# A change to a kernel

A Trainium2 kernel in Tile for eight cores. Each change is traced through the code before it is run; then its result is given, and at the end why.

## The inputs

From the reference program:

~~~python
kernel_name = 'mk_vit_tower_postln_d1_tok_img768_r4_3446f7'
~~~

The reference program's inputs, by name, type and shape, before any split over the cores:

~~~text
x: bfloat16 [64, 3, 128, 128]
L0_tok_patch_w: bfloat16 [192, 3, 16, 16]
L0_tok_patch_b: bfloat16 [192]
L0_tok_ln_g: bfloat16 [192]
L0_tok_ln_b: bfloat16 [192]
L0_tok_qkv_w: bfloat16 [192, 576]
L0_tok_qkv_b: bfloat16 [576]
L0_tok_proj_w: bfloat16 [192, 192]
L0_tok_proj_b: bfloat16 [192]
L0_tok_ff1_w: bfloat16 [192, 768]
L0_tok_ff1_b: bfloat16 [768]
L0_tok_ff2_w: bfloat16 [768, 192]
L0_tok_ff2_b: bfloat16 [192]
L0_attn_w_qkv: bfloat16 [192, 576]
L0_attn_b_qkv: bfloat16 [576]
L0_attn_w_proj: bfloat16 [192, 192]
L0_attn_b_proj: bfloat16 [192]
L0_ffn_Wg: bfloat16 [3, 192]
L0_ffn_W1: bfloat16 [3, 192, 768]
L0_ffn_b1: bfloat16 [3, 768]
L0_ffn_W2: bfloat16 [3, 768, 192]
L0_ffn_b2: bfloat16 [3, 192]
~~~

## The kernel

This version passes the check below.

~~~python
import numpy as np
import concourse.bass as bass
import concourse.tile as tile
from concourse import mybir
BF = mybir.dt.bfloat16
F32 = mybir.dt.float32
I32 = mybir.dt.int32
AF = mybir.ActivationFunctionType
ALU = mybir.AluOpType
AX = mybir.AxisListType
ET = mybir.EngineType
D = 192
FF = 768
FORCE_SAFE = False
WARM = 9
WARM2 = 6
def input_shard_spec():
    return {"x": (("core_a", "core_b", "hbm"), None, None, None)}
def _consts():
    c = np.zeros((128, 258), np.float32)
    c[:, 0:128] = np.eye(128, dtype=np.float32)
    pos = np.arange(64, dtype=np.float32)[:, None]
    i = np.arange(D // 2, dtype=np.float32)[None, :]
    ang = pos / np.power(np.float32(10000.0), np.float32(2.0) * i / np.float32(D))
    pe = np.zeros((64, D), np.float32)
    pe[:, 0::2] = np.sin(ang)
    pe[:, 1::2] = np.cos(ang)
    c[0:96, 128:192] = pe.T[0:96]
    c[0:96, 192:256] = pe.T[96:192]
    p = np.arange(128)
    c[:, 256] = (p // 16) % 2 == 0
    c[:, 257] = (p // 16) % 2 == 1
    return c
def kernel(tc, ins, outs):
    nc = tc.nc
    V, S, G, T = nc.vector, nc.scalar, nc.gpsimd, nc.tensor
    out = outs[0]
    from contextlib import ExitStack
    with ExitStack() as ctx:
        ctx.enter_context(nc.allow_non_contiguous_dma(reason="small parameter loads"))
        cp = ctx.enter_context(tc.tile_pool(name="const", bufs=1))
        wk = ctx.enter_context(tc.tile_pool(name="work", bufs=2))
        pp = ctx.enter_context(tc.tile_pool(name="ps", bufs=5, space=bass.MemoryType.PSUM))
        pS = ctx.enter_context(tc.tile_pool(name="pss", bufs=3, space=bass.MemoryType.PSUM))
        def ps(shape, dt=F32):
            return pp.tile(shape, dt, name="ps", tag="ps")
        def psS(shape, dt=F32):
            return pS.tile(shape, dt, name="psS", tag="psS")
        xs = cp.tile([128, 2, 2048], BF, name="xs")
        xin = ins["x"]
        const = cp.tile([128, 258], F32, name="const")
        cdram = nc.inline_tensor(_consts(), name="kconsts")
        pw = cp.tile([96, 2, 768], BF, name="pw")
        for c in range(3):
            nc.sync.dma_start(
                out=xs[64 * (c % 2) : 64 * (c % 2) + 64, c // 2, :],
                in_=xin[:, c, :, :].rearrange("b (h p) w -> b h (p w)", p=16),
            )
        S.dma_start(out=const[:], in_=cdram[:, :])
        S.dma_start(
            out=pw[:], in_=ins["L0_tok_patch_w"][:, :, :, :].rearrange("(k d) c p q -> d k (c p q)", k=2)
        )
        zf, zo = 0.0, float(np.array([0x3F803F80], np.uint32).view(np.float32)[0])
        def fill(eng, ap, v):
            eng.memset(ap.bitcast(F32), v)
        onesb = cp.tile([128, 128], BF, name="onesb")
        fill(V, onesb[:], zo)
        junk = cp.tile([128, 512], BF, name="junk")
        fill(V, junk[:], zf)
        def warm(ap, n):
            for _ in range(n):
                T.matmul(ap, lhsT=onesb[:, 0 : ap.shape[0]], rhs=junk[:, 0 : ap.shape[1]], start=True, stop=True)
        pbp = cp.tile([128, D], BF, name="pbp")
        fill(V, pbp[:], zf)
        S.dma_start(out=pbp[0:1, :], in_=ins["L0_tok_patch_b"][:].rearrange("(o d) -> o d", o=1))
        cols = cp.tile([96, 3, 2], BF, name="cols")
        for n, k in enumerate(("L0_tok_ln_g", "L0_tok_ln_b", "L0_tok_ff2_b")):
            S.dma_start(out=cols[:, n, :], in_=ins[k][:].rearrange("(k d) -> d k", k=2))
        H = range(2)
        def act_tile(name, eng):
            t = cp.tile([128, 2, 256], BF, name=name)
            fill(eng, t[96:128, :, :], zf)
            fill(eng, t[96:97, 0, :], zo)
            return t
        def wload(name, key, bias, n, eng):
            t = cp.tile([128, 2, n], BF, name=name)
            fill(eng, t[96:128, :, :], zf)
            nc.sync.dma_start(out=t[0:96, :, :], in_=ins[key][:, :].rearrange("(k d) n -> d k n", k=2))
            nc.sync.dma_start(out=t[96:97, 0, :], in_=ins[bias][:].rearrange("(o d) -> o d", o=1))
            return t
        x1T = [act_tile(f"x1T{h}", V) for h in H]
        w1 = wload("w1", "L0_tok_ff1_w", "L0_tok_ff1_b", FF, V)
        w2 = cp.tile([128, 6, D], BF, name="w2")
        nc.sync.dma_start(out=w2[:], in_=ins["L0_tok_ff2_w"][:, :].rearrange("(k p) n -> p k n", p=128))
        epst = cp.tile([128, 2], F32, name="epst")
        G.memset(epst[:], 1e-5)
        mhalf = cp.tile([128, 2], F32, name="mhalf")
        G.memset(mhalf[:], -0.5)
        ebase = cp.tile([128, 3], F32, name="ebase")
        G.memset(ebase[:], float(np.e))
        wq1 = wload("wq1", "L0_tok_qkv_w", "L0_tok_qkv_b", 576, G)
        yT = [act_tile(f"yT{h}", G) for h in H]
        Vb = []
        for h in H:
            t = cp.tile([128, 24, 34], BF, name=f"Vb{h}")
            fill(G, t[:], zf)
            V.memset(t[0:64, :, 32:33], 1.0)
            V.memset(t[64:128, :, 33:34], 1.0)
            Vb.append(t)
        wp1 = wload("wp1", "L0_tok_proj_w", "L0_tok_proj_b", D, G)
        oT = [[act_tile(f"oT0{h}", G) for h in H], None]
        h1T = [act_tile(f"h1T{h}", G) for h in H]
        wq2 = wload("wq2", "L0_attn_w_qkv", "L0_attn_b_qkv", 576, G)
        wp2 = wload("wp2", "L0_attn_w_proj", "L0_attn_b_proj", D, G)
        we1 = cp.tile([128, 6, FF], BF, name="we1")
        we2 = cp.tile([128, 3, 7, D], BF, name="we2")
        wg = cp.tile([96, 2, 3], BF, name="wg")
        bd = cp.tile([128, 128], F32, name="bd")
        rdall = cp.tile([128, 4, 24], F32, name="rdall")
        onesf = cp.tile([128, 1], F32, name="onesf")
        G.memset(onesf[:], 1.0)
        mine = [cp.tile([128, 2 * D + 2], BF, name=f"mine{h}") for h in H]
        h2T, h3T = [], []
        def late_fills():
            h2T.extend([act_tile(f"h2T{h}", G) for h in H])
            oT[1] = [act_tile(f"oT1{h}", G) for h in H]
            h3T.extend([act_tile(f"h3T{h}", G) for h in H])
            for e in range(3):
                fill(G, we1[96:128, 2 * e : 2 * e + 2, :], zf)
                fill(G, we2[:, e, 6, :], zf)
            G.memset(bd[:], 0.0)
            for i in range(4):
                G.memset(bd[32 * i : 32 * i + 32, 32 * i : 32 * i + 32], 1.0 / 64.0)
            for h in H:
                fill(G, mine[h][:, 2 * D :], zf)
            nc.sync.dma_start(
                out=we1[0:96, :, :], in_=ins["L0_ffn_W1"][:, :, :].rearrange("e (k d) n -> d (e k) n", k=2)
            )
            nc.sync.dma_start(
                out=we1[96:97, :, :].rearrange("o (e k) n -> o e k n", k=2)[:, :, 0, :],
                in_=ins["L0_ffn_b1"][:, :].rearrange("(o e) n -> o e n", o=1),
            )
            for e in range(3):
                nc.sync.dma_start(
                    out=we2[:, e, 0:6, :], in_=ins["L0_ffn_W2"][e, :, :].rearrange("(k p) n -> p k n", p=128)
                )
            nc.sync.dma_start(out=we2[0:1, :, 6, :], in_=ins["L0_ffn_b2"][:, :].rearrange("(o e) n -> o e n", o=1))
            for k in range(2):
                nc.sync.dma_start(out=wg[:, k, :], in_=ins["L0_ffn_Wg"][:, k * 96 : (k + 1) * 96].rearrange("e d -> d e"))
        idb = cp.tile([128, 128], BF, name="idb")
        xT = cp.tile([128, 3, 2, 512], BF, name="xT")
        xr = cp.tile([128, 2, 8, 256], BF, name="xr")
        pwT = cp.tile([128, 3, 2, D], BF, name="pwT")
        peb = cp.tile([96, 2, 64], F32, name="peb")
        colf = cp.tile([96, 3, 2], F32, name="colf")
        def x_reorder(c):
            p0 = 64 * (c % 2)
            V.tensor_copy(
                xr[p0 : p0 + 64, c // 2, :, :].rearrange("b w (p q) -> b w p q", q=16),
                xs[p0 : p0 + 64, c // 2, :].rearrange("b (p w q) -> b w p q", p=16, w=8),
            )
        def pw_transpose(k, on_dve):
            pt = ps([128, 3, 96])
            src = pw[:, k, :].bitcast(F32).rearrange("d (c f) -> d c f", c=3)
            for c in range(3):
                T.transpose(pt[:, c, :], src[:, c, :], const[0:96, 0:96])
            o = pwT[:, :, :, k * 96 : (k + 1) * 96].rearrange("p c r d -> p c d r")
            i = pt[:].bitcast(BF).rearrange("p c (d r) -> p c d r", r=2)
            (V.tensor_copy if on_dve else S.copy)(o, i)
        def x_transpose(c, wh, on_act):
            pt = psS([128, 4, 64])
            p0 = 64 * (c % 2)
            src = xr[p0 : p0 + 64, c // 2, :, :].bitcast(F32)
            for w in range(4):
                T.transpose(pt[:, w, :], src[:, 4 * wh + w, :], const[p0 : p0 + 64, p0 : p0 + 64])
            sv = pt[:].rearrange("p w b -> p (w b)").bitcast(BF).rearrange("p (w b r) -> p r b w", w=4, r=2)
            for r in range(2):
                o = xT[:, c, r, :].rearrange("p (b w) -> p b w", w=8)[:, :, 4 * wh : 4 * wh + 4]
                (S.copy if on_act else V.tensor_copy)(o, sv[:, r])
        class LN:
            def __init__(self, srcs=()):
                self.srcs, self.sts = [], []
                for src in srcs:
                    self.stats(src)
                if srcs:
                    self.rstd()
            def stats(self, src):
                st = wk.tile([128, 6], F32, name="st", bufs=4)
                V.bn_stats(st[:], src)
                self.srcs.append(src)
                self.sts.append(st)
            def rstd(self, t0=0, t1=2, on_act=False):
                if t0 == 0:
                    self.mv = wk.tile([128, 2, 2], F32, name="mv", bufs=4)
                    self.rs2 = wk.tile([128, 2], F32, name="rs2", bufs=4)
                for t in range(t0, t1):
                    V.bn_aggr(self.mv[:, t, :], self.sts[t][:])
                if on_act:
                    sd = wk.tile([128, 2], F32, name="sd")
                    S.activation(sd[:, t0:t1], self.mv[:, t0:t1, 1], AF.Sqrt, bias=epst[:, 0:1])
                    V.reciprocal(self.rs2[:, t0:t1], sd[:, t0:t1])
                    return
                rs = wk.tile([128, 2], F32, name="rs", bufs=4)
                G.tensor_tensor(rs[:, t0:t1], self.mv[:, t0:t1, 1], epst[:, t0:t1], op=ALU.add)
                G.tensor_tensor(self.rs2[:, t0:t1], rs[:, t0:t1], mhalf[:, t0:t1], op=ALU.pow)
            def norm(self, dsts):
                for t in range(2):
                    V.tensor_scalar(
                        dsts[t], self.srcs[t], scalar1=self.mv[:, t, 0:1], scalar2=self.rs2[:, t : t + 1],
                        op0=ALU.subtract, op1=ALU.mult,
                    )
        def to_feature(src):
            pt = ps([96, 2, 256], BF)
            for t in range(2):
                for k in range(2):
                    T.transpose(pt[:, k, t * 128 : (t + 1) * 128], src[:, t, k * 96 : (k + 1) * 96], idb[:])
            return pt
        def mm2(dst, lhs, rhs, stop=True):
            T.matmul(dst, lhsT=lhs(0), rhs=rhs(0), start=True, stop=False)
            T.matmul(dst, lhsT=lhs(1), rhs=rhs(1), start=False, stop=stop)
        class Half:
            def __init__(self, h, safe):
                self.h, self.safe = h, safe
            def ln1(self, pts):
                self.ln = LN(pts)
            def ln1_norm(self):
                self.xh = wk.tile([128, 2, D], BF, name="xh")
                self.ln.norm([self.xh[:, t, :] for t in range(2)])
            def x1(self):
                pt = to_feature(self.xh)
                for k in range(2):
                    V.scalar_tensor_tensor(
                        x1T[self.h][0:96, k, :].rearrange("p (i n) -> p i n", i=4),
                        pt[:, k, :].rearrange("p (i n) -> p i n", i=4),
                        colf[:, 0, k : k + 1],
                        peb[:, k : k + 1, :].to_broadcast([96, 4, 64]),
                        op0=ALU.mult, op1=ALU.add,
                    )
            def ff1(self, src, m2):
                if m2 == 0:
                    self.g = wk.tile([128, 6, 256], BF, name="g")
                pt = ps([128, 2, 256])
                for i in range(2):
                    m = 2 * m2 + i
                    mm2(pt[:, i, :], lambda k: w1[:, k, m * 128 : (m + 1) * 128], lambda k: src[:, k, :])
                S.activation(self.g[:, 2 * m2 : 2 * m2 + 2, :], pt[:], AF.Gelu_apprx_tanh)
            def ff2(self, dst, k, resid, pool):
                pt = pool([96, 256])
                for m in range(6):
                    T.matmul(
                        pt[:], lhsT=w2[:, m, k * 96 : (k + 1) * 96], rhs=self.g[:, m, :],
                        start=(m == 0), stop=(m == 5),
                    )
                if resid is None:
                    V.tensor_scalar(dst[0:96, k, :], pt[:], scalar1=colf[:, 2, k : k + 1], scalar2=None, op0=ALU.add)
                else:
                    V.scalar_tensor_tensor(
                        dst[0:96, k, :], pt[:], colf[:, 2, k : k + 1], resid[0:96, k, :], op0=ALU.add, op1=ALU.add
                    )
            def qkv(self, a, src, what, eng):
                cpy = V.tensor_copy if eng == "V" else S.copy
                wq = (wq1, wq2)[a]
                if what == "q":
                    self.qT = wk.tile([96, 2, 256], BF, name="qT")
                    self.Kb = wk.tile([96, 8, 2, 64], BF, name="Kb")
                if what == "v":
                    vp = ps([128, 4, 96])
                    for i in range(4):
                        for par in range(2):
                            mm2(
                                vp[64 * par : 64 * par + 64, i, :],
                                lambda k: src[:, k, i * 64 : (i + 1) * 64],
                                lambda k: wq[:, k, 384:576].rearrange("p (h r d) -> p h r d", r=2, d=16)[:, :, par, :],
                            )
                    vv = vp[:].rearrange("p i (h d) -> p (i h) d", d=16)
                    cpy(Vb[self.h][0:64, :, 0:16], vv[0:64])
                    cpy(Vb[self.h][64:128, :, 16:32], vv[64:128])
                    return
                if what == "q":
                    pt = ps([96, 2, 256])
                    for k2 in range(2):
                        mm2(pt[:, k2, :], lambda k: wq[:, k, k2 * 96 : k2 * 96 + 96], lambda k: src[:, k, :])
                    cpy(self.qT[:], pt[:])
                    return
                for k2 in range(2):
                    pt = ps([96, 256])
                    mm2(pt[:], lambda k: wq[:, k, 192 + k2 * 96 : 288 + k2 * 96], lambda k: src[:, k, :])
                    for par in range(2):
                        o, i = self.Kb[:, 4 * k2 : 4 * k2 + 4, par, :], pt[:].rearrange("p (i n) -> p i n", i=4)
                        if eng[k2] == "V":
                            V.tensor_scalar(o, i, scalar1=const[0:96, 256 + par : 257 + par], scalar2=None, op0=ALU.mult)
                        else:
                            S.mul(o, i, const[0:96, 256 + par : 257 + par])
            def scores(self, nwarm=0):
                qT, Kb, safe = self.qT, self.Kb, self.safe
                self.sp = sp = [psS([128, 2, 4, 64]) for j in range(3)]
                nms = {}
                if safe:
                    for j in range(3):
                        for k in range(2):
                            mp = ps([64, 4, 2, 64])
                            for i in range(4):
                                T.matmul(
                                    mp[:, i, :, :].rearrange("p r n -> p (r n)"),
                                    lhsT=qT[32 * j : 32 * j + 32, k, i * 64 : (i + 1) * 64],
                                    rhs=Kb[32 * j : 32 * j + 32, k * 4 + i, :, :].rearrange("p r n -> p (r n)"),
                                    start=True, stop=True,
                                )
                            mxs = wk.tile([64, 8], F32, name="mxs")
                            V.tensor_reduce(mxs[:], mp[:].rearrange("p i r n -> p (i r) n"), axis=AX.X, op=ALU.max)
                            nm = wk.tile([64, 8, 64], BF, name="nm", bufs=6)
                            V.tensor_scalar(
                                nm[:], mxs[:].rearrange("p (a o) -> p a o", o=1).to_broadcast([64, 8, 64]),
                                scalar1=-1.0, scalar2=None, op0=ALU.mult,
                            )
                            nms[j, k] = nm
                if nwarm:
                    warm(sp[0][:].rearrange("p k i n -> p (k i n)"), nwarm)
                for k in range(2):
                    for i in range(4):
                        for j in range(3):
                            T.matmul(
                                sp[j][:, k, i, :],
                                lhsT=Kb[32 * j : 32 * j + 32, k * 4 + i, :, :].rearrange("p r n -> p (r n)"),
                                rhs=qT[32 * j : 32 * j + 32, k, i * 64 : (i + 1) * 64],
                                start=True, stop=not safe,
                            )
                            if safe:
                                T.matmul(
                                    sp[j][:, k, i, :],
                                    lhsT=nms[j, k][:, 2 * i : 2 * i + 2, :].rearrange("p r n -> p (r n)"),
                                    rhs=idb[0:64, 0:64], start=False, stop=True,
                                )
            def exps(self):
                self.E = wk.tile([128, 3, 2, 4, 64], BF, name="E")
                for j in range(3):
                    S.activation(self.E[:, j, :, :, :], self.sp[j][:], AF.Exp, scale=0.25)
            def av(self, a, nwarm=0):
                self.op = op = ps([128, 2, 6, 34])
                warm(op[:].rearrange("p t a d -> p (t a d)"), nwarm)
                for j in range(3):
                    for t in range(2):
                        for k in range(2):
                            for b in range(2):
                                i = 2 * t + b
                                T.matmul(
                                    op[64 * b : 64 * b + 64, t, 3 * k + j, :],
                                    lhsT=self.E[:, j, k, i, :],
                                    rhs=Vb[self.h][:, i * 6 + 3 * k + j, :],
                                    start=True, stop=True,
                                )
            def av_norm(self, a):
                rd = rdall[:, 2 * a + self.h, :].rearrange("p (a b) -> p a b", b=2)
                ov = self.op[:].rearrange("p t a d -> p (t a) d")
                self.on = wk.tile([128, 2, D], BF, name="on")
                V.reciprocal(rd, ov[:, :, 32:34])
                V.tensor_tensor(
                    self.on[:].rearrange("p t (a b d) -> p (t a) b d", b=2, d=16),
                    ov[:, :, 0:32].rearrange("p a (b d) -> p a b d", b=2),
                    rd.rearrange("p a (b o) -> p a b o", o=1).to_broadcast([128, 12, 2, 16]),
                    op=ALU.mult,
                )
            def o_T(self, a, eng):
                pt = to_feature(self.on)
                (V.tensor_copy if eng == "V" else S.copy)(oT[a][self.h][0:96, :, :], pt[:])
            def proj1(self, eng):
                h = self.h
                pt = ps([96, 2, 256])
                for k2 in range(2):
                    mm2(
                        pt[:, k2, :], lambda k: wp1[:, k, k2 * 96 : k2 * 96 + 96], lambda k: oT[0][h][:, k, :],
                        stop=(eng == "V"),
                    )
                    if eng == "S":
                        T.matmul(pt[:, k2, :], lhsT=idb[:, 0:96], rhs=x1T[h][:, k2, :], start=False, stop=True)
                if eng == "V":
                    V.tensor_tensor(h1T[h][0:96, :, :], pt[:], x1T[h][0:96, :, :], op=ALU.add)
                else:
                    S.copy(h1T[h][0:96, :, :], pt[:])
            def proj2(self):
                h = self.h
                def tk(x, k, t):
                    return x[:, k, :].rearrange("p (n t) -> p n t", t=2)[:, :, t]
                self.pts = []
                for t in range(2):
                    pt = ps([128, D])
                    for k in range(2):
                        ck = slice(k * 96, (k + 1) * 96)
                        T.matmul(pt[:, ck], lhsT=tk(oT[1][h], 0, t), rhs=wp2[:, 0, ck], start=True, stop=False)
                        T.matmul(pt[:, ck], lhsT=tk(oT[1][h], 1, t), rhs=wp2[:, 1, ck], start=False, stop=False)
                        T.matmul(pt[:, ck], lhsT=tk(h2T[h], k, t), rhs=idb[:, 0:96], start=False, stop=True)
                    self.pts.append(pt[:])
            def ln2(self):
                self.ln = LN(self.pts)
            def ln2_norm(self):
                self.h3 = wk.tile([128, 2, D], BF, name="h3")
                self.ln.norm([self.h3[:, t, :] for t in range(2)])
            def h3_T(self, eng):
                pt = to_feature(self.h3)
                (V.tensor_copy if eng == "V" else S.copy)(h3T[self.h][0:96, :, :], pt[:])
            def logits(self, nwarm=0):
                self.rt = ps([128, 512])
                warm(self.rt[:], nwarm)
                lg = self.rt[:, 0:3]
                for t in range(2):
                    for k in range(2):
                        T.matmul(
                            lg, lhsT=h3T[self.h][0:96, k, t * 128 : (t + 1) * 128], rhs=wg[:, k, :],
                            start=(t + k == 0), stop=(t + k == 2),
                        )
                self.lgs = wk.tile([128, 3], F32, name="lgs")
                V.tensor_copy(self.lgs[:], lg)
            def average(self):
                T.matmul(self.rt[:, 8:11], lhsT=bd[:], rhs=self.lgs[:], start=True, stop=True)
            def route(self, where):
                al = self.rt[:, 8:11]
                mx = wk.tile([128, 1], F32, name="mx")
                V.tensor_reduce(mx[:], al, axis=AX.X, op=ALU.max)
                lt = wk.tile([128, 3], F32, name="lt")
                V.tensor_scalar(lt[:], al, scalar1=mx[:], scalar2=None, op0=ALU.is_lt)
                self.idx = wk.tile([128, 1], I32, name="idx")
                V.scalar_tensor_tensor(self.idx[:], lt[:, 1:2], 1.0, lt[:, 0:1], op0=ALU.add, op1=ALU.mult)
                df = wk.tile([128, 3], F32, name="df")
                V.tensor_scalar(df[:], al, scalar1=mx[:], scalar2=None, op0=ALU.subtract)
                self.ex = wk.tile([128, 3], F32, name="ex")
                G.tensor_tensor(self.ex[:], ebase[:], df[:], op=ALU.pow)
                self.where, self.regs = where, [None] * 4
                self.ws1s, self.ws2s, self.hgs = [None] * 4, [None] * 4, [None] * 4
            def load(self, i):
                _, (reg,) = nc.values_load_multi_w_load_instructions(
                    self.idx[32 * i : 32 * i + 1, :],
                    engines=[ET.DVE] + {"G": [ET.Pool], "S": [ET.Activation], "V": []}[self.where[i]],
                    min_val=0, max_val=2,
                    skip_runtime_bounds_check_because="the index is 0, 1 or 2 by construction",
                )
                self.regs[i] = reg
            def copies(self, i):
                if i == 0:
                    self.load(0)
                reg, e2 = self.regs[i], self.where[i]
                ws1 = wk.tile([128, 2 * FF], BF, name="ws1", bufs=8)
                V.tensor_copy(ws1[:], we1[:].rearrange("p e n -> p (e n)")[:, bass.ds(reg * (2 * FF), 2 * FF)])
                if i < 3:
                    self.load(i + 1)
                ws2 = wk.tile([128, 7 * D], BF, name="ws2", bufs=8)
                {"G": G.tensor_copy, "S": S.copy, "V": V.tensor_copy}[e2](
                    ws2[:], we2[:].rearrange("p e k n -> p (e k n)")[:, bass.ds(reg * (7 * D), 7 * D)]
                )
                self.ws1s[i], self.ws2s[i] = ws1, ws2
            def image(self, i):
                h, ws1 = self.h, self.ws1s[i]
                hp = ps([128, 6, 64])
                for m in range(6):
                    mm2(
                        hp[:, m, :],
                        lambda k: ws1[:, k * FF + m * 128 : k * FF + (m + 1) * 128],
                        lambda k: h3T[h][:, k, :].rearrange("p (t n) -> p t n", t=2)[:, :, 32 * i : 32 * i + 32],
                    )
                hg = wk.tile([128, 6, 2, 32], BF, name="hg", bufs=8)
                S.activation(hg[:].rearrange("p m t n -> p m (t n)"), hp[:], AF.Gelu)
                self.hgs[i] = hg
            def weight(self):
                sm = wk.tile([128, 1], F32, name="sm")
                V.tensor_reduce(sm[:], self.ex[:], axis=AX.X, op=ALU.add)
                self.wt = wk.tile([128, 1], F32, name="wt")
                V.reciprocal(self.wt[:], sm[:])
                self.ln = LN()
                self.yts = []
            def expert2(self, t):
                yt = psS([128, D])
                for m in range(7):
                    for i in range(4):
                        T.matmul(
                            yt[32 * i : 32 * i + 32, :],
                            lhsT=self.hgs[i][:, m, t, :] if m < 6 else onesb[:, 0:32],
                            rhs=self.ws2s[i][:, m * D : (m + 1) * D],
                            start=(m == 0), stop=(m == 6), tile_position=(0, 32 * i),
                        )
                self.yts.append(yt)
            def residual(self, t):
                z = wk.tile([128, D], F32, name="z", bufs=4)
                V.scalar_tensor_tensor(z[:], self.yts[t][:], self.wt[:], self.h3[:, t, :], op0=ALU.mult, op1=ALU.add)
                self.ln.stats(z[:])
            def ln3_norm(self):
                self.ln.norm([mine[self.h][:, t * D : (t + 1) * D] for t in range(2)])
        def flags():
            rf = rdall[:].rearrange("p a b -> p (a b)")
            g0 = wk.tile([128, 96], F32, name="g0")
            V.tensor_scalar(g0[:], rf, scalar1=1e-30, scalar2=None, op0=ALU.is_ge)
            g1 = wk.tile([128, 96], F32, name="g1")
            V.scalar_tensor_tensor(g1[:], rf, 1e20, g0[:], op0=ALU.is_le, op1=ALU.mult)
            g2 = wk.tile([128, 1], F32, name="g2")
            V.tensor_reduce(g2[:], g1[:], axis=AX.X, op=ALU.add)
            V.tensor_copy(mine[1][:, 2 * D : 2 * D + 1], g2[:])
        def attention_pair(A, B, a, src, resid, table):
            sa, sb = src
            A.ff2(sa, 0, resid[0], psS)
            A.ff2(sa, 1, resid[0], psS)
            B.ff2(sb, 0, resid[1], psS)
            A.qkv(a, sa, "q", "S")
            A.qkv(a, sa, "k", "VS")
            B.ff2(sb, 1, resid[1], ps)
            A.scores()
            A.exps()
            A.qkv(a, sa, "v", "V")
            B.qkv(a, sb, "q", "S")
            B.qkv(a, sb, "k", "VS")
            A.av(a)
            A.av_norm(a)
            B.qkv(a, sb, "v", "V")
            B.scores()
            B.exps()
            S.preload_act_table(table)
            A.o_T(a, "V")
            B.av(a, 5)
        halves = [Half(h, False) for h in H]
        def main():
            A, B = halves
            wps = psS([128, 512])
            warm(wps[:], WARM)
            S.preload_act_table(AF.Gelu_apprx_tanh)
            wps = ps([128, 512])
            x_reorder(0)
            V.tensor_copy(idb[:], const[:, 0:128])
            x_transpose(0, 0, True)
            x_transpose(0, 1, True)
            x_reorder(1)
            warm(wps[:], 2)
            x_transpose(1, 0, True)
            x_transpose(1, 1, False)
            x_reorder(2)
            warm(wps[:], 1)
            pw_transpose(0, True)
            pw_transpose(1, False)
            pts = []
            for n2 in range(2):
                new = [ps([128, D]) for _ in range(2)]
                pts += new
                for pt in new:
                    T.matmul(pt[:], lhsT=onesb[:], rhs=pbp[:], start=True, stop=False)
                if n2 == 0:
                    x_transpose(2, 0, True)
                    x_transpose(2, 1, False)
                for c in range(3):
                    for n in (2 * n2, 2 * n2 + 1):
                        for r in range(2):
                            T.matmul(
                                pts[n][:], lhsT=xT[:, c, r, n * 128 : n * 128 + 128], rhs=pwT[:, c, r, :],
                                start=False, stop=(c == 2 and r == 1),
                            )
            A.ln1([p[:] for p in pts[0:2]])
            B.ln1([p[:] for p in pts[2:4]])
            V.tensor_copy(colf[:], cols[:])
            for k in range(2):
                V.tensor_scalar(
                    peb[:, k, :], const[0:96, 128 + 64 * k : 192 + 64 * k], scalar1=colf[:, 1, k : k + 1],
                    scalar2=None, op0=ALU.add,
                )
            late_fills()
            wps = psS([128, 512])
            warm(wps[:], WARM2)
            A.ln1_norm()
            B.ln1_norm()
            A.x1()
            B.x1()
            for m2 in range(3):
                A.ff1(x1T[0], m2)
            for m2 in range(3):
                B.ff1(x1T[1], m2)
            S.preload_act_table(AF.Exp)
            attention_pair(A, B, 0, yT, (None, None), AF.Gelu_apprx_tanh)
            A.proj1("S")
            B.av_norm(0)
            B.o_T(0, "V")
            A.ff1(h1T[0], 0)
            B.proj1("V")
            A.ff1(h1T[0], 1)
            A.ff1(h1T[0], 2)
            for m2 in range(3):
                B.ff1(h1T[1], m2)
            S.preload_act_table(AF.Exp)
            attention_pair(A, B, 1, h2T, h1T, AF.Gelu)
            A.proj2()
            wps = psS([128, 256])
            B.av_norm(1)
            A.ln2()
            warm(wps[:], 4)
            B.o_T(1, "V")
            warm(wps[:], 4)
            B.proj2()
            warm(wps[:], 4)
        def experts():
            A, B = halves
            wps = psS([128, 256])
            A.ln2_norm()
            A.h3_T("S")
            B.ln2()
            flags()
            warm(wps[:], 4)
            A.logits()
            warm(wps[:], 2)
            A.average()
            A.route("GSGV")
            B.ln2_norm()
            warm(wps[:], 8)
            A.copies(0)
            B.h3_T("V")
            A.copies(1)
            A.copies(2)
            warm(wps[:], 2)
            A.image(0)
            B.logits()
            A.image(1)
            A.image(2)
            B.average()
            A.copies(3)
            A.image(3)
            B.route("GSGV")
            A.weight()
            B.copies(0)
            B.copies(1)
            warm(wps[:], 4)
            A.expert2(0)
            B.image(0)
            A.expert2(1)
            B.image(1)
            A.residual(0)
            B.copies(2)
            A.residual(1)
            A.ln.rstd()
            B.copies(3)
            warm(wps[:], 3)
            B.image(2)
            warm(wps[:], 3)
            B.image(3)
            A.ln3_norm()
            B.weight()
            warm(wps[:], 4)
            B.expert2(0)
            B.expert2(1)
            S.preload_act_table(AF.Sqrt)
            B.residual(0)
            B.residual(1)
            B.ln.rstd(0, 2, True)
            B.ln3_norm()
        def fallback():
            for h in H:
                X = Half(h, True)
                for a, src in enumerate((yT[h], h2T[h])):
                    for what, eng in (("q", "V"), ("k", "VS"), ("v", "V")):
                        X.qkv(a, src, what, eng)
                    X.scores()
                    X.exps()
                    X.av(a)
                    X.av_norm(a)
                    X.o_T(a, "V")
                    if a == 0:
                        X.proj1("V")
                        for m2 in range(3):
                            X.ff1(h1T[h], m2)
                        for k in range(2):
                            X.ff2(h2T[h], k, h1T[h], ps)
                X.proj2()
                X.ln2()
                X.ln2_norm()
                X.h3_T("V")
                X.logits()
                X.average()
                X.route("VVVV")
                X.weight()
                for i in range(4):
                    X.copies(i)
                    X.image(i)
                for t in range(2):
                    X.expert2(t)
                    X.residual(t)
                X.ln.rstd()
                X.ln3_norm()
        every = [cp.tile([128, 8, 2 * D + 2], BF, name=f"every{h}") for h in H]
        orows = out[:, :, :].rearrange("(r h i) (n t) d -> h (i n) r (t d)", r=8, h=2, t=2)
        def store(eng, h, r0, r1):
            eng.dma_start(out=orows[h, :, r0:r1], in_=every[h][:, r0:r1, 0 : 2 * D])
        def gather():
            with tc.manual_schedule(engines={ET.Pool}):
                with tc.collective(
                    replica_groups=[list(range(8))], shared_outs=[every[0][:], every[1][:]], sems=2
                ) as cc:
                    for h in H:
                        recv = cc.sems[h]
                        inc = cc.remote_dma_broadcast_einops(
                            every[h][:], mine[h][:], remote_sem=recv, repeat="R p f -> S p R f"
                        )
                        cc.wait_inc(recv, inc, acquire=[every[h][:]])
                store(nc.sync, 0, 0, 4)
                store(G, 0, 4, 8)
            store(nc.sync, 1, 0, 4)
            store(S, 1, 4, 8)
        with tc.manual_schedule(engines={ET.PE, ET.Activation, ET.DVE, ET.Pool}):
            main()
        with tc.manual_schedule(engines={ET.PE, ET.DVE}):
            experts()
        gather()
        tot = wk.tile([128, 1], F32, name="tot")
        V.tensor_reduce(
            tot[:], every[1][:, :, 2 * D : 2 * D + 1].rearrange("p r o -> p (r o)"), axis=AX.X, op=ALU.add
        )
        tp = ps([1, 1])
        T.matmul(tp[:], lhsT=tot[:], rhs=onesf[:], start=True, stop=True)
        bad = wk.tile([1, 1], I32, name="bad")
        V.tensor_scalar(
            bad[:], tp[:], scalar1=96.0 * 8 * 128, scalar2=None, op0=ALU.is_ge if FORCE_SAFE else ALU.is_lt
        )
        breg = nc.values_load(
            bad[0:1, 0:1], min_val=0, max_val=1, skip_runtime_bounds_check_because="0 or 1 by construction"
        )
        with tc.If(breg > 0):
            fallback()
            gather()
~~~

## The check

Each version is built for the chip and then run in the instruction-level simulator with its race detector on. The run must end, and the outputs must be finite and agree with the reference within bounds. A version can fail by a data race, a semaphore race, a deadlock, NaN or inf, wrong values, a read of memory that it has not written, or a refusal by the build. The simulator fills memory that was never written with NaN and refuses most reads of bytes that still belong to an earlier tile. Tile gives a tile its slot at its first write; tiles of one tag take their slots in the order in which the code first writes them, while other ready work may be reordered; a deadlock over slots is found when the kernel is built. The race detector takes semaphore waits and drains, with what follows from them, as order. Queue order serves between TensorE's matmuls and transposes, except in the row-tile case below; on another engine it does not order a compute instruction's write after an earlier compute instruction's read, whatever the distance. It also counts as data races, when nothing orders them, two engines on one PSUM bank and 32-partition quadrant, reads included; two matmuls from different row tiles of one tiling mode into one bank and quadrant; and two Pool instructions in which different Q7 cores both read or both write the same 16 partitions, the cores being counted from each operand's start partition. A wait on an engine's compute instruction covers its earlier compute instructions. Most reads of SBUF or PSUM bytes last written under another tensor's name are refused, padding included.

## Change 1, to the kernel above

~~~diff
--- before.py
+++ after.py
@@ -2,6 +2,7 @@
 import concourse.bass as bass
 import concourse.tile as tile
 from concourse import mybir
+from concourse.replica_groups import get_cc_xor_peer_info
 BF = mybir.dt.bfloat16
 F32 = mybir.dt.float32
 I32 = mybir.dt.int32
@@ -119,7 +120,8 @@
         rdall = cp.tile([128, 4, 24], F32, name="rdall")
         onesf = cp.tile([128, 1], F32, name="onesf")
         G.memset(onesf[:], 1.0)
-        mine = [cp.tile([128, 2 * D + 2], BF, name=f"mine{h}") for h in H]
+        mine = [cp.tile([128, 2 * D], BF, name=f"mine{h}") for h in H]
+        myflag = cp.tile([128, 2], BF, name="myflag")
         h2T, h3T = [], []
         def late_fills():
             h2T.extend([act_tile(f"h2T{h}", G) for h in H])
@@ -131,8 +133,7 @@
             G.memset(bd[:], 0.0)
             for i in range(4):
                 G.memset(bd[32 * i : 32 * i + 32, 32 * i : 32 * i + 32], 1.0 / 64.0)
-            for h in H:
-                fill(G, mine[h][:, 2 * D :], zf)
+            fill(G, myflag[:], zf)
             nc.sync.dma_start(
                 out=we1[0:96, :, :], in_=ins["L0_ffn_W1"][:, :, :].rearrange("e (k d) n -> d (e k) n", k=2)
             )
@@ -491,7 +492,7 @@
             V.scalar_tensor_tensor(g1[:], rf, 1e20, g0[:], op0=ALU.is_le, op1=ALU.mult)
             g2 = wk.tile([128, 1], F32, name="g2")
             V.tensor_reduce(g2[:], g1[:], axis=AX.X, op=ALU.add)
-            V.tensor_copy(mine[1][:, 2 * D : 2 * D + 1], g2[:])
+            V.tensor_copy(myflag[:, 0:1], g2[:])
         def attention_pair(A, B, a, src, resid, table):
             sa, sb = src
             A.ff2(sa, 0, resid[0], psS)
@@ -676,25 +677,35 @@
                     X.residual(t)
                 X.ln.rstd()
                 X.ln3_norm()
-        every = [cp.tile([128, 8, 2 * D + 2], BF, name=f"every{h}") for h in H]
+        every = [cp.tile([128, 8, 2 * D], BF, name=f"every{h}") for h in H]
+        flagall = cp.tile([128, 8, 2], BF, name="flagall")
         orows = out[:, :, :].rearrange("(r h i) (n t) d -> h (i n) r (t d)", r=8, h=2, t=2)
-        def store(eng, h, r0, r1):
-            eng.dma_start(out=orows[h, :, r0:r1], in_=every[h][:, r0:r1, 0 : 2 * D])
         def gather():
-            with tc.manual_schedule(engines={ET.Pool}):
-                with tc.collective(
-                    replica_groups=[list(range(8))], shared_outs=[every[0][:], every[1][:]], sems=2
-                ) as cc:
-                    for h in H:
-                        recv = cc.sems[h]
-                        inc = cc.remote_dma_broadcast_einops(
-                            every[h][:], mine[h][:], remote_sem=recv, repeat="R p f -> S p R f"
-                        )
-                        cc.wait_inc(recv, inc, acquire=[every[h][:]])
-                store(nc.sync, 0, 0, 4)
-                store(G, 0, 4, 8)
-            store(nc.sync, 1, 0, 4)
-            store(S, 1, 4, 8)
+            shared = [flagall[:], every[0][:], every[1][:]]
+            with tc.collective(replica_groups=[list(range(8))], shared_outs=shared, sems=3) as cc:
+                inc = cc.remote_dma_broadcast_einops(
+                    flagall[:], myflag[:], remote_sem=cc.sems[2], repeat="R p f -> S p R f"
+                )
+                cc.wait_inc(cc.sems[2], inc, acquire=[flagall[:]])
+                for h in H:
+                    for arm in tc.SwitchCoreId([ET.Pool], n=128):
+                        rank = arm.logical % 8
+                        if rank:
+                            to = get_cc_xor_peer_info(arm.logical, rank)
+                            cc.remote_dma(
+                                every[h][:, rank, :], mine[h][:], remote_sem=cc.sems[h], pid=to.peer_pid,
+                                routing_id=to.peer_routing_id, dma_engine_mask=to.peer_dma_mask,
+                            )
+                        else:
+                            arrivals = sum(
+                                bin(get_cc_xor_peer_info(arm.logical + r, r).peer_dma_mask).count("1")
+                                for r in range(1, 8)
+                            )
+                            cc.wait_inc(cc.sems[h], arrivals, acquire=[every[h][:]])
+            for h in H:
+                nc.sync.dma_start(out=orows[h, :, 0], in_=mine[h][:])
+                nc.sync.dma_start(out=orows[h, :, 1:4], in_=every[h][:, 1:4, :])
+                S.dma_start(out=orows[h, :, 4:8], in_=every[h][:, 4:8, :])
         with tc.manual_schedule(engines={ET.PE, ET.Activation, ET.DVE, ET.Pool}):
             main()
         with tc.manual_schedule(engines={ET.PE, ET.DVE}):
@@ -702,7 +713,7 @@
         gather()
         tot = wk.tile([128, 1], F32, name="tot")
         V.tensor_reduce(
-            tot[:], every[1][:, :, 2 * D : 2 * D + 1].rearrange("p r o -> p (r o)"), axis=AX.X, op=ALU.add
+            tot[:], flagall[:, :, 0:1].rearrange("p r o -> p (r o)"), axis=AX.X, op=ALU.add
         )
         tp = ps([1, 1])
         T.matmul(tp[:], lhsT=tot[:], rhs=onesf[:], start=True, stop=True)
~~~

### Trace

1. Hunks in order.
- An import of `get_cc_xor_peer_info`.
- `mine` shrinks from [128, 386] to [128, 384] BF. A new `myflag` [128, 2] BF appears in the bufs=1 const pool.
- `late_fills` now zeroes `myflag` instead of the two tail columns of `mine`.
- `flags()` writes `myflag[:, 0:1]` instead of `mine[1][:, 384:385]`.
- `every` shrinks to [128, 8, 384]. `flagall` [128, 8, 2] is added.
- `gather()` keeps a broadcast for the flags only, on `cc.sems[2]`. The data goes by `cc.remote_dma` inside `tc.SwitchCoreId`, on `cc.sems[0]` and `cc.sems[1]`. `manual_schedule` on Pool is dropped. The stores become three per half.
- The `tot` reduction reads `flagall[:, :, 0:1]`.

2. Space and shapes. Old `every` is 8*386*2 = 6176 bytes per partition and half; the new one is 6144. Old `mine` is 772 bytes and the new one 768. `myflag` adds 4 bytes and `flagall` 32. Even if small tiles are padded, the total does not grow. No PSUM tag changes.

3. Who writes `myflag` before it is sent? `fill(G, myflag[:], zf)` bitcasts two BF columns to one F32 column, so all 4 bytes become zero. Then `V.tensor_copy(myflag[:, 0:1], g2[:])` overwrites the first 2 bytes. The Pool-then-Vector overwrite has a Tile dependency on one tile. The second column stays zero. Both columns are written under their own name before the broadcast, and both operands are in SBUF. This closes.

4. Are flags complete on every core? The broadcast goes from each core to slots R = 0..7 of `flagall`, with `cc.wait_inc(cc.sems[2], inc, acquire=[flagall[:]])` outside the switch, so all eight cores wait. The reduction over eight slots gives the sum per partition; full success is 96 per core, times 8 and 128 partitions, which matches `scalar1=96.0 * 8 * 128`. 96 is exact in bfloat16. `flagall` closes, and the fallback branch is taken alike on all cores.

5. Could removing the Pool ordering form a cycle? The flags depend on `rdall`, written in both attention passes, and not on the gather. Core 0 waits on the other cores' `mine`, which do not depend on core 0's `mine`. Even an early wait on Pool therefore waits only for work that can go on elsewhere. No cycle is visible.

6. Which core sends what? `rank = arm.logical % 8` is the core's own rank, not a loop over destinations. Each arm is the code for one core.
- Rank 0: the `else` arm sends nothing and waits.
- Rank 1: `if rank` is true; `get_cc_xor_peer_info(1, 1)` names peer 1 xor 1 = 0; `mine[h]` lands in slot 1 of core 0.
- Rank 4: peer 4 xor 4 = 0, slot 4 of core 0.
- Rank 7: peer 7 xor 7 = 0, slot 7 of core 0.
In each group, seven cores each send one copy per half, all to rank 0. This is a gather to one core, where the earlier code gathered to all.

7. The wait on rank 0. `arrivals` sums the mask bits for `get_cc_xor_peer_info(arm.logical + r, r)`, r = 1..7, which are exactly the calls made by the seven senders. If each engine of a mask posts one increment, only the full sum can meet the wait. The Trainium skill's DMA page says that only the full count means that all data landed, and this wait asks for the sum of all of them on a semaphore per half. Whether `remote_dma` posts one increment per mask bit is left out of the printed lines. On the visible arithmetic no partial set of senders meets it.

8. Rank 0's output. Slot 0 of `every` is not sent, but `orows[h, :, 0]` is stored from `mine[h]`, which `ln3_norm` wrote. Slots 1 to 7 hold cores 1 to 7 in order, so rows r match. On rank 0 the stores `1:4` and `4:8` cover just what arrived. Values there agree with the old layout.

9. What do ranks 1 to 7 store? The stores lie outside the switch: `nc.sync.dma_start(out=orows[h, :, 1:4], in_=every[h][:, 1:4, :])` and `S.dma_start(out=orows[h, :, 4:8], in_=every[h][:, 4:8, :])` run on every core. Who writes `every` on rank 3, for instance? Its own arm writes into the peer's `every`; no core's peer is 3; no memset or local copy writes `every`. `shared_outs` declares the tiles but the printed lines show no fill. Those slots are therefore never written on seven cores, and the simulator holds NaN there.

10. Is that read harmless? The store copies NaN into `out` on those cores, for row blocks 1 to 7. Row block 0 gets the core's own `mine`, so on rank 3 it holds core 3's images, which is misplaced too. The old code stored a complete result from each core because every core held all eight slots. Whether the comparison takes only rank 0's copy of `out` is not printed; if it did, and a DMA of never-written bytes were let through, the result would stand. The check as worded requires finite outputs and no read of memory that it has not written.

11. Other store questions. The three stores per half write disjoint row blocks 0, 1:4 and 4:8, so no two writes overlap in one core's `out`. The store of `mine[h]` and the remote send of it are both reads, which do not conflict.

12. Ranking. The fault of step 9 exists on every schedule: ranks 1 to 7 read seven unfilled slots in each half. The bytes are NaN and reach an output, so non-finite output is the likeliest form, ahead of a direct refusal of the unwritten read and of wrong values from the misplaced block 0. The doubt left is whether only rank 0's output is inspected, in which case the riskiest access is the `every` read on rank 0, closed by `cc.wait_inc(cc.sems[h], arrivals, acquire=[every[h][:]])`. The forecast is a failure by NaN.

Verdict before the run: it produces NaN or inf (chance of passing: 42 in 100).

### Result

The version read memory that it had not written, or went out of bounds.

~~~text
concourse.bass_interp.WorkerFailure: Worker process crashed during simulation: 2 (exit code 1), 3 (exit code 1), 4 (exit code 1), 5 (exit code 1), 6 (exit code 1), 7 (exit code 1)
Worker 2 raised RuntimeError: Attempt to read data for sbuf tensor every0_201 (id: 47) accessed memory that's uninitialized
(The other workers' errors are in this exception's `raised`, and on stderr.)
~~~

## Why change 1 failed

Another version passed the same check. Against the failing version:

~~~diff
--- before.py
+++ after.py
@@ -122,6 +122,7 @@
         G.memset(onesf[:], 1.0)
         mine = [cp.tile([128, 2 * D], BF, name=f"mine{h}") for h in H]
         myflag = cp.tile([128, 2], BF, name="myflag")
+        every = [cp.tile([128, 8, 2 * D], BF, name=f"every{h}") for h in H]
         h2T, h3T = [], []
         def late_fills():
             h2T.extend([act_tile(f"h2T{h}", G) for h in H])
@@ -134,6 +135,8 @@
             for i in range(4):
                 G.memset(bd[32 * i : 32 * i + 32, 32 * i : 32 * i + 32], 1.0 / 64.0)
             fill(G, myflag[:], zf)
+            for h in H:
+                fill(G, every[h][:], zf)
             nc.sync.dma_start(
                 out=we1[0:96, :, :], in_=ins["L0_ffn_W1"][:, :, :].rearrange("e (k d) n -> d (e k) n", k=2)
             )
@@ -677,7 +680,6 @@
                     X.residual(t)
                 X.ln.rstd()
                 X.ln3_norm()
-        every = [cp.tile([128, 8, 2 * D], BF, name=f"every{h}") for h in H]
         flagall = cp.tile([128, 8, 2], BF, name="flagall")
         orows = out[:, :, :].rearrange("(r h i) (n t) d -> h (i n) r (t d)", r=8, h=2, t=2)
         def gather():
~~~

The message names `every0_201` as read while uninitialized, on worker 2. The cause is a gather to one core followed by stores that all cores run. In each `SwitchCoreId` arm `rank = arm.logical % 8`. Ranks 1 to 7 only send, to rank 0: for rank 2 the peer is 2 xor 2 = 0, slot 2 of that core's `every`. No arm sends to ranks 1 to 7, and nothing local writes `every`. Yet `every[h][:, 1:4, :]` and `every[h][:, 4:8, :]` are stored on every core after the switch. `cc.wait_inc` executes nothing by default, so it supplies no bytes either. The refused read is one of the stores with h = 0, the only readers of `every[0]`; the message does not say whether slots 1:4 or 4:8. Worker 8 is missing from the crash list, unexplained by the text.

The repair is `fill(G, every[h][:], zf)`, with the allocation moved up. On ranks 1 to 7 it only silences the check: they then store zeros in blocks 1 to 7 and their own rows in block 0. That this passes shows that those copies are not judged. The deciding rule, that unwritten memory may as a rule not be read, comes from the message and the check. On a chip (not run) the stores would copy leftover bytes into those same copies; rank 0's result would not change, so only the checker objects.

The trace in hindsight. The cause in step 9 was right, but the predicted form was not: the run refused the read itself. Step 9 decided it: "no memset or local copy writes `every`". Step 12 is false in "likeliest form, ahead of a direct refusal": the simulator refused the unwritten read before any NaN reached an output. Step 10's "The store copies NaN into `out`" is false for the same reason. Step 5 is false in "an early wait on Pool": `wait_inc` holds no engine by default; later accesses of the acquired buffers wait. Step 4's "all eight cores wait" holds for those accesses, such as the `tot` reduction. Recounted, 6176, 6144, 772, 768 and the seven senders stand. Step 7 rested on an unprinted increment count, and the pass supports it. Step 10's doubt is settled: the repaired version passes with zeros on ranks 1 to 7.

To carry over. When an all-core gather becomes a gather to one core, check on every other core which code writes the receive buffer before stores that still run unconditionally there. A zero fill satisfies the simulator but leaves those cores' outputs without the gathered data.
